# A change to a kernel

A Trainium2 kernel in raw Bass. Each change is traced through the code before it is run; then its result is given, and at the end why.

## The inputs

From the reference program:

~~~python
kernel_name = 'mk_audio_tower_d1_tok_aud1d768_r4_af593a'
~~~

The reference program's inputs, by name, type and shape:

~~~text
x: float32 [4, 120000]
L0_tok_cw0: float32 [128, 1, 10]
L0_tok_cb0: float32 [128]
L0_tok_gw0: float32 [128]
L0_tok_gb0: float32 [128]
L0_tok_cw1: float32 [128, 128, 3]
L0_tok_cb1: float32 [128]
L0_tok_gw1: float32 [128]
L0_tok_gb1: float32 [128]
L0_tok_cw2: float32 [128, 128, 3]
L0_tok_cb2: float32 [128]
L0_tok_gw2: float32 [128]
L0_tok_gb2: float32 [128]
L0_tok_cw3: float32 [128, 128, 3]
L0_tok_cb3: float32 [128]
L0_tok_gw3: float32 [128]
L0_tok_gb3: float32 [128]
L0_tok_cw4: float32 [128, 128, 3]
L0_tok_cb4: float32 [128]
L0_tok_gw4: float32 [128]
L0_tok_gb4: float32 [128]
L0_tok_cw5: float32 [128, 128, 2]
L0_tok_cb5: float32 [128]
L0_tok_gw5: float32 [128]
L0_tok_gb5: float32 [128]
L0_tok_pw: float32 [192, 128]
L0_tok_pb: float32 [192]
L0_attn_W_Q: float32 [12, 192, 64]
L0_attn_b_Q: float32 [12, 64]
L0_attn_W_K: float32 [12, 192, 64]
L0_attn_b_K: float32 [12, 64]
L0_attn_W_V: float32 [12, 192, 64]
L0_attn_b_V: float32 [12, 64]
L0_attn_W_O: float32 [12, 64, 192]
L0_attn_b_O: float32 [192]
L0_ffn_gate_w: float32 [192, 8]
L0_ffn_gate_b: float32 [8]
L0_ffn_w1: float32 [8, 192, 768]
L0_ffn_b1: float32 [8, 768]
L0_ffn_w2: float32 [8, 768, 192]
L0_ffn_b2: float32 [8, 192]
~~~

## The kernel

This version passes the check below. Parts that the changes do not touch are left out, as marked.

~~~python
from contextlib import ExitStack
import numpy as np
import concourse.bass as bass
from concourse import mybir
BATCH, SAMPLES = 4, 120000
COLS, PITCH = 125, 126
ROWS = [192, 96, 48, 24, 12, 6]
CONV_LAYERS, CH, GROUP = 6, 128, 4
TAPS0, STRIDE0 = 10, 5
PER_COL = SAMPLES // COLS
SUB, NBLK = 6, 32
WIN = STRIDE0 * (SUB - 1) + TAPS0
WSCALE = 64.0
BLK_STEP = SUB * STRIDE0
D, HEADS, DH, EXPERTS, FF = 192, 12, 64, 8, 768
D1 = D - 128
PAIRS = HEADS // 2
TOK = ROWS[5] * COLS
SEQ = TOK - 1
# ... lines 20 to 28 left out
SCALE = DH ** -0.5
MASKED = -1.0e5
ACT_ENGINE, DVE_ENGINE = "act", "dve"
# ... lines 32 to 35 left out
def tower_jobs():
    jobs = []
# ... lines 38 to 56 left out
    jobs += [("xtr", (0,), (DVE_ENGINE,)), ("xtr", (1,), (ACT_ENGINE,)), ("xtr", (2,), (DVE_ENGINE,))]
    jobs += [("q", (), (ACT_ENGINE,)), ("k", (), (ACT_ENGINE,)), ("v", (), (ACT_ENGINE,))]
    jobs += [("s", (k,), (ACT_ENGINE,)) for k in range(2)]
    return jobs
PROBS = 3
Z_AT = TT * 128
TILE_ORDER = (0, 4, 1, 5, 2, 3)
STEPS = 2 * TT
def pair_jobs(last):
    jobs = []
    for k in range(STEPS):
        ahead = k + 2
        if ahead < STEPS:
            jobs.append(("s", (ahead,), (ACT_ENGINE,)))
        elif ahead == STEPS + 1 and not last:
            jobs.append(("s", (STEPS,), (ACT_ENGINE,)))
        if k in (TT - 1, TT) and not last:
            jobs.append(("q" if k == TT - 1 else "k", (), (ACT_ENGINE,)))
        jobs.append(("pt", (k,), (DVE_ENGINE, ACT_ENGINE) if TILE_ORDER[k % TT] >= 4 else (DVE_ENGINE,)))
        if k:
            jobs.append(("z", (k - 1,), (ACT_ENGINE,)))
    if not last:
        jobs.append(("s", (STEPS + 1,), (ACT_ENGINE,)))
    jobs.append(("z", (STEPS - 1,), (ACT_ENGINE,)))
    if not last:
        jobs.append(("v", (), (ACT_ENGINE,)))
    jobs.append(("zt", (), (DVE_ENGINE,)))
    return jobs
def samples_jobs():
    return [("xt", (0,), (DVE_ENGINE,)), ("xt", (1,), (DVE_ENGINE,)), ("gram", (), (DVE_ENGINE,)),
            ("taps", (), (DVE_ENGINE,)), ("chan", (), (DVE_ENGINE,)), ("group", (0,), (DVE_ENGINE,))]
def post_jobs():
    jobs = [("wo", (0,), (DVE_ENGINE,)), ("wo", (1,), (DVE_ENGINE,))]
    xt0, xt1, gram, taps, chan, group = samples_jobs()
    jobs += [xt0, xt1, gram, ("tr", (0,), (DVE_ENGINE,)), ("tr", (1,), (ACT_ENGINE,)), taps,
# ... lines 92 to 99 stand in the diff
        POST: post_jobs()}
def ring_length(phase):
    return sum(job[0] != "z" for job in JOBS[phase])
while (ring_length(TOWER) + ring_length(LAST_PAIR) + ring_length(POST)) % 4:
    JOBS[POST].append(("pad", (), (DVE_ENGINE,)))
assert ring_length(SETUP) % 4 == 0 and ring_length(PAIR) % 4 == 0
PHASES = (SETUP, TOWER, PAIR, LAST_PAIR, POST)
def ring_positions(phase):
    positions, r, of_pt = [], 0, {}
    for kind, args, _ in JOBS[phase]:
        if kind == "z":
            positions.append(of_pt[args])
            continue
# ... lines 113 to 117 left out
RING = {f: ring_positions(f) for f in PHASES}
RING0 = {SETUP: 0, TOWER: 0, PAIR: ring_length(TOWER), LAST_PAIR: ring_length(TOWER),
# ... lines 120 to 122 left out
def readers(phase, engine):
    return sum(engine in job[2] for job in JOBS[phase])
# ... lines 125 to 127 left out
COUNTS = {
    "ps_full": tuple(len(JOBS[f]) for f in PHASES),
    "act_freed": tuple(readers(f, ACT_ENGINE) for f in PHASES),
    "dve_freed": tuple(readers(f, DVE_ENGINE) for f in PHASES),
    "x_loaded": (32, 32, 0, 0, 0),
    "var_ready": (1, CONV_LAYERS - 1 + LN_PARTS, 0, 0, 2),
    "rstd_ready": (1, CONV_LAYERS - 1 + LN_PARTS, 0, 0, 2),
# ... lines 135 to 167 left out
def at(sem, phase, k, b=None, pr=None):
    setup, *each = COUNTS[sem]
# ... lines 170 to 182 left out
    for n, (kind, args, who) in enumerate(JOBS[phase]):
        if ACT_ENGINE not in who:
# ... lines 185 to 202 left out
    before = sum(len(NORM_CHUNKS[i]) for i in range(1, layer))
    edge = 0
    for n, rows in enumerate(NORM_CHUNKS[layer]):
# ... lines 206 to 218 left out
def audio_tower(nc, ins, out):
# ... lines 220 to 223 left out
    with ctx:
        def sb(name, shape, dt=fp32):
            return ctx.enter_context(nc.sbuf_tensor(name, shape, dt))
        def sem(name):
            return ctx.enter_context(nc.semaphore(name))
        ident = sb("ident", [128, 128])
        ident_h = sb("ident_h", [128, 128], fp16)
        ident_b = sb("ident_b", [128, 128], bf16)
        causal_b = sb("causal_b", [128, 128], bf16)
        group_avg = sb("group_avg", [128, 128])
        cwt = [None] + [sb(f"cwt{l}", [CH, 2, 2 if l == 5 else 3, CH], fp16) for l in range(1, CONV_LAYERS)]
        cw0t = sb("cw0t", [3 * WIN, SUB, CH], fp16)
# ... lines 236 to 238 left out
        gram = sb("gram", [WIN, WIN + 1])
        tap_sums = sb("tap_sums", [TAPS0, TAPS0 + 1])
        quad = sb("quad", [CH, TAPS0])
        ones_col = sb("ones_col", [128, 1])
        wscale_col = sb("wscale_col", [128, 1])
        carry = sb("carry", [128, 2])
        pwt = sb("pwt", [CH, D])
        channel_par = sb("channel_par", [CH, 3, CONV_LAYERS])
# ... lines 247 to 252 left out
        bqkv = sb("bqkv", [128, 3, PAIRS])
# ... lines 254 to 259 left out
        before = sb("before", [128, 128])
# ... lines 261 to 294 left out
        xa = sb("xa", [PITCH, PER_COL + BLK_STEP + 2])
        xstack = sb("xstack", [PITCH, NBLK, 3 * WIN], fp16)
# ... lines 297 to 344 left out
        assert cursor[0] >= attention_end
# ... lines 346 to 360 left out
        assert cursor[0] <= heads_first
# ... lines 362 to 365 left out
        for _ in range(2):
# ... lines 367 to 373 left out
        assert cursor[0] <= ARENA - EXPERTS * (FF + PAIRS * D + D), cursor[0]
        ps = ctx.enter_context(nc.psum_tensor("ps", [128, 8 * 512], fp32))
        def slot(n):
            return ps[:, (n % 4) * 1024:(n % 4 + 1) * 1024]
        def bank(n, i):
            return ps[:, (n % 4) * 1024 + 512 * i:(n % 4) * 1024 + 512 * i + 512]
# ... lines 380 to 385 stand in the diff
        cw0_stacked = sem("cw0_stacked")
        q_bias_scaled = sem("q_bias_scaled")
        experts_loaded = sem("experts_loaded")
        moe_consts = sem("moe_consts")
        tiles_ready = sem("tiles_ready")
        xtile_loaded = [sem(f"xtile_loaded_{par}") for par in range(2)]
        rest_loaded = [sem(f"rest_loaded_{par}") for par in range(2)]
        scatter_begun = [sem(f"scatter_begun_{par}") for par in range(2)]
        out_scattered = [sem(f"out_scattered_{par}") for par in range(2)]
# ... lines 395 to 401 stand in the diff
            assert at(name, phase, k, 0, 0) > 0, (name, phase, k)
            eng.wait_ge(S[name], at(name, phase, k, b, pr))
        def first_layer_rows(a, piece):
            j, i = piece // 3, piece % 3
            rows = a[:, 24 * j * PITCH:24 * (j + 1) * PITCH].rearrange("p (k m c) -> p m k c", m=SUB, c=PITCH)
            return rows[:, 2 * i:2 * i + 2, :, :]
        def split_views(layer, piece):
            if layer == 0:
                src = stage[:, piece % STAGES, :].rearrange("p (m k c) -> p m k c", m=2, c=PITCH)
                return src, first_layer_rows(hs[0][0], piece), first_layer_rows(hs[0][1], piece)
# ... lines 412 to 418 stand in the diff
                sp.dma_start(dst, src, allow_slow_non_contiguous=True).then_inc(loaded, 16)
                n_dmas[loaded] += 1
# ... lines 421 to 431 stand in the diff
            load(bo_b[:, :], ins["L0_attn_b_O"].partition_broadcast(128))
            load(gate_b[:, :], ins["L0_ffn_gate_b"].partition_broadcast(128))
# ... lines 434 to 443 stand in the diff
                    for buf, rows in ((wqkv0, (0, 128)), (wqkv1[0:D1], (128, D)), (wqkv1[D1:128], (128, D))):
                        if isinstance(pr, int):
                            src = w[pr, rows[0]:rows[1], :, :]
                        else:
                            src = w[bass.ds(pr, 1), rows[0]:rows[1], :, :].rearrange("a d h m -> (a d) h m")
                        sp.dma_start(buf[:, n, :].rearrange("p (h m) -> p h m", h=2), src
                                     ).then_inc(S["w_loaded"], 16)
            def stack_heads(phase, b, pr=None):
                for hh in range(2):
                    if hh == 1 and phase == PAIR:
                        wait(sp, "ps_full", phase, job_index(phase, "s", (STEPS - 1,)) + 1, b, pr)
                    rows = slice(DH * hh, DH * hh + DH)
                    halves = [slice(DH * part, DH * part + DH) for part in range(2)]
                    if hh == 0:
                        wait(sp, "q_split", phase, 1, b, pr)
                    for part in range(2):
                        sp.dma_start(q_stack[halves[part], hh, :], q_parts[rows, part, :]
                                     ).then_inc(S[f"head{hh}_stacked"], 16)
                    if hh == 0:
                        wait(sp, "parts_ready", phase, 1, b, pr)
                    for part in range(2):
                        sp.dma_start(k_stack[halves[part], hh, :, :], k_parts[rows, :, :]
                                     ).then_inc(S[f"head{hh}_stacked"], 16)
            load_pair(0)
            sp.wait_ge(pads_ready, 3)
# ... lines 469 to 484 left out
            def load_experts(some):
                for e in some:
                    sp.dma_start(w1b[0:D1, e, :], ins["L0_ffn_w1"][e, 128:D, :]).then_inc(experts_loaded, 16)
# ... lines 488 to 493 left out
            sp.dma_start(w1b[D1:D1 + 1, :, :], ins["L0_ffn_b1"].unsqueeze(0)).then_inc(experts_loaded, 16)
            sp.dma_start(b2[0:1, :, :], ins["L0_ffn_b2"].unsqueeze(0)).then_inc(experts_loaded, 16)
# ... lines 496 to 500 left out
            wait(sp, "ps_full", LAST_PAIR, len(JOBS[LAST_PAIR]), b)
            for e in range(EXPERTS):
                sp.dma_start(w1a[:, e, :], ins["L0_ffn_w1"][e, 0:128, :]).then_inc(experts_loaded, 16)
            wait(sp, "ends_ready", MOE, 0)
            for e in range(EXPERTS):
                end = sp.value_load(ends[0:1, e:e + 1], min_val=REGION * e, max_val=REGION * e + BATCH * SEQ)
                sp.dma_start(slot_dram[bass.ds(end, 128), :], empty_slot[:, :]).then_inc(slots_cleared, 16)
# ... lines 508 to 510 left out
            def load_x(i, par, first=False):
# ... lines 512 to 514 left out
                sp.dma_start(xtile[par], slot_dram[bass.ds(row_of(j), 128), 0:D]).then_inc(xtile_loaded[par], 16)
            def load_rest(i, par, first=False):
# ... lines 517 to 520 left out
                sp.dma_start(rest[par], slot_dram[bass.ds(row_of(j), 128), D:ROW]).then_inc(rest_loaded[par], 16)
# ... lines 522 to 541 left out
        @block.gpsimd
        def _(pool):
            steps = [0]
            def const(ins_, wait_last=True):
                steps[0] += 1
                ins_.then_inc(consts_ready, 1)
# ... lines 548 to 557 stand in the diff
            const(g.memset(group_avg[:, :], 1.0 / GROUP))
            const(g.affine_select(out=group_avg[:, :], in_=group_avg[:, :], compare_op=ALU.is_ge, fill=0.0,
                                  base=0, pattern=[[-GROUP, 128 // GROUP], [0, GROUP]], channel_multiplier=1))
            const(g.affine_select(out=group_avg[:, :], in_=group_avg[:, :], compare_op=ALU.is_ge, fill=0.0,
                                  base=GROUP - 1, pattern=[[GROUP, 128 // GROUP], [0, GROUP]],
                                  channel_multiplier=-1))
# ... lines 564 to 570 stand in the diff
            const(g.affine_select(out=before[:, :], in_=before[:, :], compare_op=ALU.is_gt, fill=0.0, base=0,
                                  pattern=[[1, 128]], channel_multiplier=-1))
            const(g.memset(segment[:, :, :], 1.0))
            const(g.memset(segment[:, :, 0:1], 0.0))
            for first in (region_first, taken):
                const(g.iota(first[:, :], pattern=[[REGION, EXPERTS]], base=0, channel_multiplier=0,
                             allow_small_or_imprecise_dtypes=True))
            const(g.iota(token_no[:, :], pattern=[[128, TT]], base=0, channel_multiplier=1,
                         allow_small_or_imprecise_dtypes=True))
            const(g.iota(edges[:, :], pattern=[[128, TILES]], base=0, channel_multiplier=0,
                         allow_small_or_imprecise_dtypes=True))
            const(g.iota(tile_ids[:, :], pattern=[[1, 32]], base=0, channel_multiplier=0,
                         allow_small_or_imprecise_dtypes=True))
# ... lines 584 to 595 stand in the diff
                    wait(pool, "ps_full", phase, job_index(phase, "v", ()) + 1, b, pr)
                times = wscale_col[:, :].unsqueeze(2).to_broadcast([128, 3, 128])
                g.tensor_tensor(w0_parts[:, 0, :, :], wqkv0[:, :, :], times, ALU.mult)
                g.tensor_tensor(w1_high[:, :, :], wqkv1[:, :, :], times, ALU.mult)
                g.tensor_tensor(wqkv0[:, :, :], wqkv0[:, :, :], times, ALU.mult)
                g.tensor_tensor(wqkv1[:, :, :], wqkv1[:, :, :], times, ALU.mult).then_inc(S["w_step"], 1)
# ... lines 602 to 605 left out
            def group_rstd(phase, k, b=None):
                wait(pool, "var_ready", phase, k, b)
                g.tensor_tensor(tmp[:, 2:3], tmp[:, 1:2], neg_half[:, 0:1], ALU.pow).then_inc(S["rstd_ready"], 1)
            def split_next(b, pr):
                wait(pool, "head1_stacked", PAIR, 0, b, pr)
                once = ones_col[:, :].to_broadcast([128, TOK])
                for kind, full, parts in (("q", q_full, q_parts), ("k", k_full, k_parts)):
                    wait(pool, "act_freed", PAIR, freed(PAIR, ACT_ENGINE, job_index(PAIR, kind, ())), b, pr)
                    g.tensor_tensor(parts[:, 0, :], full, once, ALU.mult).then_inc(S[f"{kind}_high"], 1)
# ... lines 615 to 626 stand in the diff
                load_samples((b + 1) & (BATCH - 1))
                for n in range(1, CONV_LAYERS):
                    group_rstd(TOWER, n, b)
                for p in range(LN_PARTS):
                    two = slice(2 * p, 2 * p + 2)
                    wait(pool, "var_ready", TOWER, CONV_LAYERS + p, b)
# ... lines 633 to 640 left out
                group_rstd(POST, 2, b)
                wait(pool, "slots_ready", POST, 1, b)
                g.tensor_tensor(carry[:, 0:1], ones_col[:, :], ones_col[:, :], ALU.mult
                                ).then_inc(S["scatters_begun"], 1)
                for t in range(TT):
                    rows = SEQ - 128 * (TT - 1) if t == TT - 1 else 128
                    pool.indirect_dma_start(out=slot_dram,
                                            out_offset=bass.IndirectOffsetOnAxis(ap=slots[0:rows, t:t + 1], axis=0),
                                            in_=token_rows[0:rows, t, :], in_offset=None
                                            ).then_inc(S["scattered"], 16)
                wait(pool, "scattered", POST, 16 * TT, b)
                g.tensor_tensor(carry[:, 1:2], ones_col[:, :], ones_col[:, :], ALU.mult).then_inc(S["rows_free"], 1)
            wait(pool, "ps_full", MOE, 0)
            wait(pool, "rows_free", MOE, 0)
            steps[0] = 0
            def moe_const(ins_):
                steps[0] += 1
                ins_.then_inc(moe_consts, 1)
                pool.wait_ge(moe_consts, steps[0])
# ... lines 660 to 678 left out
        def _(act):
            a = nc.scalar
            def jobs_of(phase):
                for n in ACT_ORDER[phase]:
                    kind, args, who = JOBS[phase][n]
                    yield slot_of(phase, n), n, kind, args
            for g, n, kind, args in jobs_of(SETUP):
                wait(act, "ps_full", SETUP, n + 1)
                if kind == "cw0t":
                    src = bank(g, 0).bitcast(fp16)[0:3 * WIN, 0:SUB * CH].rearrange("p (m c) -> p m c", m=SUB)
                    a.activation(cw0f[:, :], bank(g, 1)[0:TAPS0, 0:CH], ACT.Copy)
                    a.activation(cw0t[:, :, :], src, ACT.Copy).then_inc(S["act_freed"], 1)
                elif kind == "pwt":
                    a.activation(pwt[:, :], bank(g, 0)[:, 0:D], ACT.Copy).then_inc(S["act_freed"], 1)
# ... lines 693 to 710 left out
            def attention_job(phase, g, n, kind, args, b, pr=None):
# ... lines 712 to 751 left out
                else:
                    assert kind == "z"
                    (k,) = args
                    i, hh = TILE_ORDER[k % TT], k // TT
# ... lines 756 to 759 left out
            act.wait_ge(params_loaded, 16 * n_dmas[params_loaded])
            act.wait_ge(q_bias_scaled, 1)
            with act.Fori(0, BATCH) as b:
                layer = 0
                for g, n, kind, args in jobs_of(TOWER):
                    if kind == "conv":
# ... lines 766 to 769 left out
                        rows = cut[0]
# ... lines 771 to 829 left out
        def _(dve):
            v = nc.vector
            state = {"phase": SETUP, "n": 0, "b": None, "pr": None}
# ... lines 833 to 836 left out
                ins_.then_inc(S["dve_step"], 1)
                dve.wait_ge(S["dve_step"], at("dve_step", state["phase"], state["n"], state["b"], state["pr"]))
            def carry_wait():
                v.memset(spare[:, 3:4], 0.0)
            def leave():
                index = PHASES.index(state["phase"])
# ... lines 843 to 856 stand in the diff
                o = STRIDE0 * m
                last = v.tensor_copy(cw0pad[:, m, o:o + TAPS0], cw0s[:, :])
            step(last)
            for m in range(SUB):
                o = STRIDE0 * m
                v.tensor_copy(cw0pad[:, m, WIN + o:WIN + o + TAPS0], cw0pad[:, m, o:o + TAPS0])
# ... lines 863 to 873 stand in the diff
                v.scalar_tensor_tensor(out=cwt[l][:, 1, :, :], in0=src, scalar=WSCALE, in1=cwt[l][:, 0, :, :],
                                       op0=ALU.mult, op1=ALU.subtract).then_inc(S["dve_freed"], 1)
            def group_stats(layer, pieces, b):
                step(last_bn[0])
                carry_wait()
                step(v.bn_aggr(mv[:, :], bn[:, 0:pieces, :].rearrange("p n s -> p (n s)")))
                step(v.tensor_tensor(ms[:, 0:1], mv[:, 0:1], channel_par[:, 0, layer:layer + 1], ALU.add))
                v.scalar_tensor_tensor(out=ms[:, 1:2], in0=ms[:, 0:1], scalar=ms[:, 0:1], in1=mv[:, 1:2],
                                       op0=ALU.mult, op1=ALU.add).then_inc(S["channel_stats"], 1)
            def group_affine(phase, layer, g, n, b=None):
# ... lines 884 to 886 left out
                dve.wait_ge(S["dve_freed"], at("dve_freed", phase, freed(phase, DVE_ENGINE, n), b))
                step(v.scalar_tensor_tensor(out=tmp[:, 0:1], in0=gm[:, 0:1], scalar=gm[:, 0:1], in1=gm[:, 1:2],
                                            op0=ALU.mult, op1=ALU.subtract))
                v.tensor_scalar(tmp[:, 1:2], tmp[:, 0:1], -1.0, EPS, ALU.mult, ALU.add
                                ).then_inc(S["var_ready"], 1)
                step(v.tensor_tensor(tmp[:, 3:4], channel_par[:, 0, layer:layer + 1], gm[:, 0:1], ALU.subtract))
                wait(dve, "rstd_ready", phase, {SETUP: 1, TOWER: layer, POST: 2}[phase], b)
                scale = affine[:, 0:1] if layer else tmp[:, 0:1]
                step(v.tensor_tensor(scale, tmp[:, 2:3], channel_par[:, 1, layer:layer + 1], ALU.mult))
                if layer == 0:
                    v.tensor_scalar(affine[:, 0:1], scale, 1.0 / WSCALE, None, ALU.mult)
                v.scalar_tensor_tensor(out=affine[:, 1:2], in0=tmp[:, 3:4], scalar=scale,
                                       in1=channel_par[:, 2, layer:layer + 1], op0=ALU.mult, op1=ALU.add
# ... lines 900 to 931 left out
            def scaled_part(p, b):
                two = slice(2 * p, 2 * p + 2)
                wait(dve, "rstd_ready", TOWER, CONV_LAYERS + p, b)
                v.scalar_tensor_tensor(out=lnb[:, two], in0=lnmv[:, two, 0], scalar=-1.0, in1=lnr[:, two],
                                       op0=ALU.mult, op1=ALU.mult).then_inc(S["ln_scaled"], 1)
# ... lines 937 to 973 left out
            def attention_job(phase, n, kind, args, b, pr=None):
                g = slot_of(phase, n)
                wait(dve, "ps_full", phase, n + 1, b, pr)
                if kind in ("q", "k"):
                    wait(dve, "act_freed", phase, freed(phase, ACT_ENGINE, n), b, pr)
# ... lines 979 to 1003 left out
            def split_samples(phase, b=None):
                wait(dve, "x_loaded", phase, 32 if phase == SETUP else 0, b)
                main = xa[:, 0:PER_COL].rearrange("p (n k) -> p n k", k=BLK_STEP)
                tail = xa[:, BLK_STEP:BLK_STEP + PER_COL].rearrange("p (n k) -> p n k", k=BLK_STEP)[:, :, 0:WIN - BLK_STEP]
                v.tensor_copy(xstack[:, :, 0:BLK_STEP], main)
                step(v.tensor_copy(xstack[:, :, BLK_STEP:WIN], tail))
                v.tensor_tensor(xstack[:, :, WIN:WIN + BLK_STEP], main, xstack[:, :, 0:BLK_STEP], ALU.subtract)
                v.tensor_tensor(xstack[:, :, WIN + BLK_STEP:2 * WIN], tail, xstack[:, :, BLK_STEP:WIN], ALU.subtract)
                v.tensor_copy(xstack[:, :, 2 * WIN:3 * WIN], xstack[:, :, 0:WIN]).then_inc(S["x_split"], 1)
            def samples_job(phase, n, b=None):
                kind, args, _ = JOBS[phase][n]
# ... lines 1015 to 1022 left out
                elif kind in ("gram", "taps"):
                    wait(dve, "ps_full", phase, n + 1, b)
                    dst, m = (gram, WIN) if kind == "gram" else (tap_sums, TAPS0)
                    v.tensor_copy(dst[:, 0:m], bank(g, 0)[0:m, 0:m])
                    v.tensor_copy(dst[:, m:m + 1], bank(g, 1)[0:m, 0:1]).then_inc(S["dve_freed"], 1)
                elif kind == "chan":
                    wait(dve, "ps_full", phase, n + 1, b)
                    count = float(COLS * ROWS[0] - 1)
                    bias = channel_par[:, 0, 0:1]
                    v.tensor_scalar(ms[:, 0:1], bank(g, 0)[:, TAPS0:TAPS0 + 1], 1.0 / count, bias, ALU.mult,
                                    ALU.add)
                    v.tensor_tensor(quad[:, :], bank(g, 0)[:, 0:TAPS0], cw0n[:, :], ALU.mult
                                    ).then_inc(S["dve_freed"], 1)
                    dve.wait_ge(S["dve_freed"], at("dve_freed", phase, freed(phase, DVE_ENGINE, n), b))
                    step(v.reduce_sum(mv[:, 0:1], quad[:, :], AX.X))
                    step(v.scalar_tensor_tensor(out=tmp[:, 0:1], in0=ms[:, 0:1], scalar=2.0, in1=bias,
                                                op0=ALU.mult, op1=ALU.subtract))
                    step(v.tensor_tensor(tmp[:, 1:2], tmp[:, 0:1], bias, ALU.mult))
                    v.scalar_tensor_tensor(out=ms[:, 1:2], in0=mv[:, 0:1], scalar=1.0 / count,
                                           in1=tmp[:, 1:2], op0=ALU.mult, op1=ALU.add
                                           ).then_inc(S["channel_stats"], 1)
# ... lines 1044 to 1058 stand in the diff
                    if kind == "conv0":
                        if (24 * args[0], args[1]) == (FIRST_OVER_ROWS, 0):
                            wait(dve, "rows_free", TOWER, 0, b)
                        wait(dve, "act_freed", TOWER, freed(TOWER, ACT_ENGINE, n), b)
                        split((0, 3 * args[0] + args[1]), b)
                    elif kind == "group":
# ... lines 1065 to 1068 left out
                        if 1 <= layer <= 4:
                            r = 0
                            for c, rows in enumerate(NORM_CHUNKS[layer]):
                                wait(dve, "norm_done", TOWER, norm_chunk_of(layer, r), b)
                                split((layer, c), b)
                                r += rows
# ... lines 1075 to 1077 left out
                    elif kind == "conv":
# ... lines 1079 to 1082 left out
                        wait(dve, "act_freed", TOWER, freed(TOWER, ACT_ENGINE, n), b)
                        rows = ys[layer].rearrange("p (r c) -> p r c", c=PITCH)
                        for c in cut:
                            if r + c == ROWS[layer]:
                                v.bn_stats(bn[:, pieces, :], rows[:, r:r + c - 1, 0:COLS])
                                last_bn[0] = v.bn_stats(bn[:, pieces + 1, :], rows[:, r + c - 1, 0:COLS - 1])
                                pieces += 2
                            else:
                                last_bn[0] = v.bn_stats(bn[:, pieces, :], rows[:, r:r + c, 0:COLS])
                                pieces += 1
                            r += c
                    elif kind == "embed":
# ... lines 1095 to 1105 left out
                        dve.wait_ge(S["dve_freed"], at("dve_freed", TOWER, freed(TOWER, DVE_ENGINE, n), b))
# ... lines 1107 to 1139 left out
                for n, (kind, args, who) in enumerate(JOBS[POST]):
# ... lines 1141 to 1147 left out
                    if kind == "wo":
                        take_token_rows(g, args[0], lambda i, k, m: h[0:m, i, :] if k == 1 else h[:, i:i + 2, :])
                        dve.wait_ge(S["dve_freed"], at("dve_freed", POST, freed(POST, DVE_ENGINE, n), b))
# ... lines 1151 to 1159 left out
                    elif kind == "gate":
# ... lines 1161 to 1165 left out
                        dve.wait_ge(S["dve_freed"], at("dve_freed", POST, freed(POST, DVE_ENGINE, n), b))
# ... lines 1167 to 1177 left out
                    elif kind == "rank":
# ... lines 1179 to 1182 left out
                        dve.wait_ge(S["dve_freed"], at("dve_freed", POST, freed(POST, DVE_ENGINE, n), b))
# ... lines 1184 to 1255 left out
        def _(pe):
            t = nc.tensor
            def slot_free(phase, n, b=None, pr=None):
                if phase in (PAIR, LAST_PAIR):
# ... lines 1260 to 1262 left out
                    jobs = [m for m, position in enumerate(RING[of]) if position == r]
# ... lines 1264 to 1284 left out
            def samples_job(phase, n, b=None):
                kind, args, _ = JOBS[phase][n]
# ... lines 1287 to 1290 left out
                if kind == "xt":
                    if args[0] == 0:
                        wait(pe, "x_split", phase, 2 if phase == SETUP else 1, b)
                    half = NBLK // 2
                    for i in range(half):
                        dst = bank(g, i // 8).bitcast(fp16)[0:3 * WIN, (i % 8) * PITCH:(i % 8 + 1) * PITCH]
                        last = t.transpose(dst, xstack[:, half * args[0] + i, :], ident_h[0:PITCH, 0:PITCH])
                elif kind == "gram":
                    for k in range(NBLK - 1):
                        x = xa[0:COLS, BLK_STEP * k:BLK_STEP * k + WIN]
                        flags = dict(start=k == 0, stop=k == NBLK - 2)
                        t.matmul(bank(g, 0)[0:WIN, 0:WIN], x, x, **flags)
                        last = t.matmul(bank(g, 1)[0:WIN, 0:1], x, ones_col[0:COLS, :], **flags)
                elif kind == "taps":
                    wait(pe, "dve_freed", phase, freed(phase, DVE_ENGINE, before(n)), b)
                    carry_wait(g)
                    for m in range(SUB):
                        o = STRIDE0 * m
                        flags = dict(start=m == 0, stop=False)
                        pick_ = ident[0:WIN, o:o + TAPS0]
                        t.matmul(bank(g, 0)[0:TAPS0, 0:TAPS0], pick_, gram[:, o:o + TAPS0], **flags)
                        t.matmul(bank(g, 1)[0:TAPS0, 0:1], pick_, gram[:, WIN:WIN + 1], **flags)
                    for m in range(SUB):
                        o = BLK_STEP * (NBLK - 1) + STRIDE0 * m
                        cols = COLS - 1 if m == SUB - 1 else COLS
                        flags = dict(start=False, stop=m == SUB - 1)
                        x = xa[0:cols, o:o + TAPS0]
                        t.matmul(bank(g, 0)[0:TAPS0, 0:TAPS0], x, x, **flags)
                        last = t.matmul(bank(g, 1)[0:TAPS0, 0:1], x, ones_col[0:cols, :], **flags)
                elif kind == "chan":
                    wait(pe, "dve_freed", phase, freed(phase, DVE_ENGINE, before(n)), b)
                    last = t.matmul(bank(g, 0)[:, 0:TAPS0 + 1], cw0f[:, :], tap_sums[:, :], start=True, stop=True)
                else:
                    assert kind == "group"
# ... lines 1325 to 1335 stand in the diff
                    continue
                if kind == "cwt":
                    (l,) = args
                    taps = 2 if l == 5 else 3
                    w = cwn[l].rearrange("p (i k) -> p k i", k=taps)
                    for k in range(taps):
                        last = t.transpose(bank(n, 0)[:, k * CH:(k + 1) * CH], w[:, k, :], ident[:, :])
                elif kind == "cw0t":
                    pe.wait_ge(cw0_stacked, 1)
                    dst = bank(n, 0).bitcast(fp16)
                    t.transpose(bank(n, 1)[0:TAPS0, 0:CH], cw0n[:, :], ident[:, :])
                    for m in range(SUB):
                        last = t.transpose(dst[0:3 * WIN, m * CH:(m + 1) * CH], cw0pad[:, m, :], ident_h[:, :])
                elif kind == "pwt":
                    t.transpose(bank(n, 0)[:, 0:128], pwn[:, 0, :], ident[:, :])
                    last = t.transpose(bank(n, 0)[:, 128:D], pwn[0:D1, 1, :], ident[0:D1, 0:D1])
                else:
                    last = t.transpose(bank(n, 0)[:, 0:128], ident[:, :], ident[:, :])
                last.then_inc(S["ps_full"], 1)
            def token_transposes(g, part):
                for i in range(TT):
                    m = tile_rows(i)
                    if part == 0:
                        last = t.transpose(slot(g)[:, 128 * i:128 * i + m], xn[0:m, i, 0:128], ident[0:m, 0:m])
                    else:
                        last = t.transpose(slot(g)[0:D1, 128 * i:128 * i + m], xn[0:m, i, 128:D], ident[0:m, 0:m])
# ... lines 1362 to 1367 left out
            def attention_job(phase, n, kind, args, b, pr=None):
# ... lines 1369 to 1371 left out
                if kind in ("q", "k"):
                    if kind == "q":
                        wait(pe, "w_split", phase, 0, b, pr)
                    if kind == "q" and phase == TOWER:
                        keep_busy(g, 3)
                        wait(pe, "dve_freed", TOWER, freed(TOWER, DVE_ENGINE, n - 1), b)
                        wait(pe, "act_freed", TOWER, freed(TOWER, ACT_ENGINE, n - 1), b)
# ... lines 1379 to 1392 left out
                elif kind == "s":
                    (k,) = args
                    i, hh = TILE_ORDER[k % TT], k % STEPS // TT
# ... lines 1396 to 1409 left out
                    for lo in range(0, end, 512):
                        hi = min(lo + 512, end)
                        diagonal = lo <= 128 * i < hi
                        for a, (q, keys) in enumerate(terms):
                            last = t.matmul(slot(g)[0:m, lo:hi], q, keys[:, lo:hi], start=a == 0,
                                            stop=a == len(terms) - 1 and not diagonal)
                        if diagonal:
                            last = t.matmul(slot(g)[0:m, 128 * i:end], ident_b[0:m, 0:m], causal_b[0:m, 0:m],
                                            start=False, stop=True)
                elif kind == "pt":
# ... lines 1420 to 1423 left out
                    for c in range(i + 1):
                        kk = tile_rows(c)
                        last = t.transpose(slot(g)[0:kk, 128 * c:128 * c + m],
                                           prob[k % PROBS][0:m, 128 * c:128 * c + kk], ident[0:m, 0:m])
                elif kind == "z":
                    (k,) = args
                    i, hh = TILE_ORDER[k % TT], k // TT
# ... lines 1431 to 1434 left out
                    wait(pe, "dve_freed", phase, freed(phase, DVE_ENGINE, done), b, pr)
                    if i >= 4:
                        wait(pe, "act_freed", phase, freed(phase, ACT_ENGINE, done), b, pr)
                    for c in range(i + 1):
                        kk = tile_rows(c)
                        last = t.matmul(slot(g)[0:m, Z_AT:Z_AT + DH], probt[k % 2][0:kk, c, 0:m],
                                        vt[0:kk, c, DH * hh:DH * hh + DH], start=c == 0, stop=c == i)
                else:
                    assert kind == "zt"
                    done = job_index(phase, "z", (STEPS - 1,))
                    wait(pe, "act_freed", phase, freed(phase, ACT_ENGINE, done), b, pr)
                    for i in range(TT):
# ... lines 1447 to 1453 stand in the diff
                    if kind in ("q", "k", "v", "s"):
                        attention_job(TOWER, n, kind, args, b)
                        continue
                    slot_free(TOWER, n, b)
                    if kind == "conv0":
                        j, i = args
                        for k in range(2):
                            last = t.matmul(bank(g, k)[:, 0:4 * PITCH], cw0t[:, 2 * i + k, :],
                                            xt[:, 4 * j:4 * j + 4, :].rearrange("p k c -> p (k c)"),
                                            start=True, stop=True)
                    elif kind == "group":
# ... lines 1465 to 1467 left out
                    elif kind == "conv":
# ... lines 1469 to 1471 left out
                        taps = 2 if layer == 5 else 3
                        parts = [a.rearrange("p (r c) -> p r c", c=PITCH) for a in hs[layer - 1]]
                        terms = [(tap, w, 0) for tap in range(taps) for w in (0, 1)]
                        terms += [(tap, 0, 1) for tap in range(taps)]
                        for k, c in enumerate(cut):
                            need = 2 * (r + c) - 2 + taps - 1
# ... lines 1478 to 1482 left out
                            for tap, w, x in terms:
# ... lines 1484 to 1486 left out
                                last = t.matmul(bank(g, k)[:, 0:c * PITCH].rearrange("p (r c) -> p r c", c=PITCH),
                                                cwt[layer][:, w, tap, :], parts[x][:, f:f + 2 * c - 1:2, :],
                                                start=(tap, w, x) == terms[0], stop=(tap, w, x) == terms[-1])
                            r += c
                    elif kind == "embed":
# ... lines 1492 to 1495 left out
                        for q, i in enumerate((2 * args[0], 2 * args[0] + 1)):
                            m = tile_rows(i)
                            last = t.matmul(bank(g, 0)[0:m, q * D:(q + 1) * D],
                                            h5t[:, 128 * i:128 * i + m], pwt[:, :], start=True, stop=True)
                    else:
                        assert kind == "xtr"
# ... lines 1502 to 1506 left out
                        for i in range(TT):
                            m = tile_rows(i)
                            last = t.transpose(bank(g, 0).bitcast(fp16)[:, 128 * i:128 * i + m],
                                               xn_operand[args[0]][0:m, i, :], ident_h[0:m, 0:m])
                    last.then_inc(S["ps_full"], 1)
                with pe.Fori(0, PAIRS - 1) as pr:
                    for n, (kind, args, who) in enumerate(JOBS[PAIR]):
                        attention_job(PAIR, n, kind, args, b, pr)
                for n, (kind, args, who) in enumerate(JOBS[LAST_PAIR]):
                    attention_job(LAST_PAIR, n, kind, args, b)
                for n, (kind, args, who) in enumerate(JOBS[POST]):
                    g = slot_of(POST, n)
                    if (kind, args) != ("tr", (1,)):
                        slot_free(POST, n, b)
                    if (kind, args) == ("tr", (0,)):
                        slot_free(POST, n + 1, b)
                    if kind in ("xt", "gram", "taps", "chan", "group"):
# ... lines 1524 to 1529 stand in the diff
                            for a in range(PAIRS):
                                last = t.matmul(bank(g, q // 2)[0:m, (q % 2) * D:(q % 2 + 1) * D],
                                                zt[:, a, 128 * i:128 * i + m], wo[:, a, :], start=a == 0,
                                                stop=a == PAIRS - 1)
                    elif kind == "tr":
# ... lines 1535 to 1537 left out
                    elif kind == "gate":
                        wait(pe, "dve_freed", POST, freed(POST, DVE_ENGINE, job_index(POST, "tr", (0,))), b)
                        wait(pe, "act_freed", POST, freed(POST, ACT_ENGINE, job_index(POST, "tr", (1,))), b)
# ... lines 1541 to 1550 left out
                    else:
                        last = t.transpose(bank(g, 0)[:, 0:128], ident[:, :], ident[:, :])
# ... lines 1553 to 1557 left out
            def make_xt(i, par):
                pe.wait_ge(xtile_loaded[par], i * 16 + 16)
                t.transpose(bank(0, par)[:, 0:128], xtile[par][:, 0:128], ident[:, :])
                t.transpose(bank(0, par)[0:D1, 128:256], xtile[par][:, 128:D], ident[:, :]).then_inc(xt_full, 1)
# ... lines 1562 to 1626 left out
    arrays, args = {}, {}
# ... lines 1628 to 1630 left out
        args[name] = nc.dram_tensor(f"in_{name}", a.shape, mybir.dt.from_np(a.dtype), kind="ExternalInput").ap()
# ... lines 1632 to 1635 left out
~~~

## The check

Each version is built for the chip and then run in the instruction-level simulator with its race detector on. The run must end, and the outputs must be finite and agree with the reference within bounds. A version can fail by a data race, a semaphore race, a deadlock, NaN or inf, wrong values, a read of memory that it has not written, or a refusal by the build. The simulator fills memory that was never written with NaN and refuses most reads of bytes that still belong to an earlier tile.

## Change 1, to the kernel above

~~~diff
--- before.py
+++ after.py
@@ -92,8 +92,10 @@
              chan, ("gate", (), (DVE_ENGINE,)), group, ("rank", (), (DVE_ENGINE,))]
     return jobs
 def setup_jobs():
-    jobs = [("cwt", (l,), (DVE_ENGINE,)) for l in range(1, CONV_LAYERS)]
-    jobs += [("cw0t", (), (ACT_ENGINE,)), ("pwt", (), (ACT_ENGINE,))] + samples_jobs()
+    xt0, xt1, gram, taps, chan, group = samples_jobs()
+    cwt = [None] + [("cwt", (l,), (DVE_ENGINE,)) for l in range(1, CONV_LAYERS)]
+    jobs = [cwt[1], cwt[2], cwt[3], ("cw0t", (), (ACT_ENGINE,)), gram, xt0, taps, chan, xt1, group,
+            ("pwt", (), (ACT_ENGINE,)), cwt[4], cwt[5]]
     return jobs + [("pad", (), (ACT_ENGINE,))] * (-len(jobs) % 4)
 SETUP, TOWER, PAIR, LAST_PAIR, POST, MOE = range(6)
 JOBS = {SETUP: setup_jobs(), TOWER: tower_jobs(), PAIR: pair_jobs(False), LAST_PAIR: pair_jobs(True),
@@ -380,6 +382,7 @@
         S = {name: sem(name) for name in COUNTS}
         consts_ready = sem("consts_ready")
         weights_loaded = sem("weights_loaded")
+        first_loaded = sem("first_loaded")
         params_loaded = sem("params_loaded")
         slots_cleared = sem("slots_cleared")
         pads_ready = sem("pads_ready")
@@ -395,7 +398,9 @@
         xt_full, hid_full, hidt_full, y_full = sem("xt_full"), sem("hid_full"), sem("hidt_full"), sem("y_full")
         xt_taken, hid_taken, y_taken = sem("xt_taken"), sem("hid_taken"), sem("y_taken")
         hidt_taken_dve, hidt_taken_act = sem("hidt_taken_dve"), sem("hidt_taken_act")
-        N_CONSTS = 26
+        WARM_CONSTS, FIRST_CONSTS = 2, 5
+        N_PADS = 6
+        N_CONSTS = 27
         N_MOE_CONSTS = 2
         block = ctx.enter_context(nc.Block())
         def wait(eng, name, phase, k, b=None, pr=None):
@@ -412,7 +417,7 @@
             r = sum(NORM_CHUNKS[layer][:piece])
             cut = slice(r * PITCH, (r + NORM_CHUNKS[layer][piece]) * PITCH)
             return ys[layer][:, cut], hs[layer][0][:, cut], hs[layer][1][:, cut]
-        n_dmas = {weights_loaded: 0, params_loaded: 0}
+        n_dmas = {weights_loaded: 0, first_loaded: 0, params_loaded: 0}
         @block.sync
         def _(sp):
             def load(dst, src, loaded=params_loaded):
@@ -421,11 +426,17 @@
             def col(a):
                 return a.rearrange("(p a) -> p a", a=1)
             load(cw0n[:, :], ins["L0_tok_cw0"].rearrange("o i k -> o (i k)"), weights_loaded)
+            for n, name in enumerate(("cb", "gw", "gb")):
+                load(channel_par[:, n, 0:1], col(ins[f"L0_tok_{name}0"]), first_loaded)
             for l in range(1, CONV_LAYERS):
                 load(cwn[l], ins[f"L0_tok_cw{l}"].rearrange("o i k -> o (i k)"), weights_loaded)
             load(pwn[:, 0, :], ins["L0_tok_pw"][0:128, :], weights_loaded)
             load(pwn[0:D1, 1, :], ins["L0_tok_pw"][128:D, :], weights_loaded)
-            for l in range(CONV_LAYERS):
+            for n, name in enumerate("QKV"):
+                for hh in range(2):
+                    load(bqkv[DH * hh:DH * hh + DH, n, :],
+                         ins[f"L0_attn_b_{name}"].rearrange("(a h) m -> h m a", h=2)[hh, :, :], first_loaded)
+            for l in range(1, CONV_LAYERS):
                 for n, name in enumerate(("cb", "gw", "gb")):
                     load(channel_par[:, n, l:l + 1], col(ins[f"L0_tok_{name}{l}"]))
             load(pb_b[:, :], ins["L0_tok_pb"].partition_broadcast(128))
@@ -434,10 +445,6 @@
             load(gw0[:, :], ins["L0_ffn_gate_w"][0:128, :])
             load(gw1[:, :], ins["L0_ffn_gate_w"][128:D, :])
             load(wo[:, :, :], ins["L0_attn_W_O"].rearrange("(a h) m d -> (h m) a d", h=2))
-            for n, name in enumerate("QKV"):
-                for hh in range(2):
-                    load(bqkv[DH * hh:DH * hh + DH, n, :],
-                         ins[f"L0_attn_b_{name}"].rearrange("(a h) m -> h m a", h=2)[hh, :, :])
             def load_pair(pr):
                 for n, name in enumerate("QKV"):
                     w = ins[f"L0_attn_W_{name}"].rearrange("(a h) d m -> a d h m", h=2)
@@ -548,10 +555,27 @@
                 if wait_last:
                     pool.wait_ge(consts_ready, steps[0])
             g = nc.gpsimd
-            for m in (ident, ident_h, ident_b):
+            def identity(m):
                 const(g.memset(m[:, :], 0.0))
                 const(g.affine_select(out=m[:, :], in_=m[:, :], compare_op=ALU.not_equal, fill=1.0, base=0,
                                       pattern=[[-1, 128]], channel_multiplier=1))
+            def load_samples(b):
+                x = ins["x"][b:b + 1, :] if isinstance(b, int) else ins["x"][bass.ds(b, 1), :]
+                rows = x.rearrange("a (p n) -> (a p) n", n=PER_COL)
+                pool.dma_start(xa[0:COLS, 0:PER_COL], rows).then_inc(S["x_loaded"], 16)
+                pool.dma_start(xa[0:COLS - 1, PER_COL:PER_COL + STRIDE0], rows[1:COLS, 0:STRIDE0]
+                               ).then_inc(S["x_loaded"], 16)
+            identity(ident_h)
+            assert steps[0] == WARM_CONSTS
+            g.tensor_tensor(carry[:, 1:2], ident_h[:, 0:1], ident_h[:, 0:1], ALU.mult).then_inc(S["rows_free"], 1)
+            pool.wait_ge(S["rows_free"], 1)
+            pool.wait_ge(S["x_split"], 1)
+            load_samples(0)
+            identity(ident)
+            const(g.memset(ones_col[:, :], 1.0))
+            assert steps[0] == FIRST_CONSTS
+            const(g.memset(xstack[:, :, :], 0.0))
+            identity(ident_b)
             const(g.memset(causal_b[:, :], 0.0))
             const(g.affine_select(out=causal_b[:, :], in_=causal_b[:, :], compare_op=ALU.is_ge, fill=MASKED,
                                   base=0, pattern=[[-1, 128]], channel_multiplier=1))
@@ -564,7 +588,6 @@
             const(g.iota(prefer[:, :], pattern=[[-1, EXPERTS]], base=EXPERTS, channel_multiplier=0,
                          allow_small_or_imprecise_dtypes=True))
             const(g.memset(neg_half[:, :], -0.5))
-            const(g.memset(ones_col[:, :], 1.0))
             const(g.memset(wscale_col[:, :], WSCALE))
             const(g.memset(ones[:, :], 1.0))
             const(g.memset(before[:, :], 1.0))
@@ -584,12 +607,6 @@
             const(g.iota(tile_firsts[:, :], pattern=[[128, 32]], base=0, channel_multiplier=0,
                          allow_small_or_imprecise_dtypes=True))
             assert steps[0] == N_CONSTS
-            def load_samples(b):
-                x = ins["x"][b:b + 1, :] if isinstance(b, int) else ins["x"][bass.ds(b, 1), :]
-                rows = x.rearrange("a (p n) -> (a p) n", n=PER_COL)
-                pool.dma_start(xa[0:COLS, 0:PER_COL], rows).then_inc(S["x_loaded"], 16)
-                pool.dma_start(xa[0:COLS - 1, PER_COL:PER_COL + STRIDE0], rows[1:COLS, 0:STRIDE0]
-                               ).then_inc(S["x_loaded"], 16)
             def split_weights(phase, b=None, pr=None):
                 wait(pool, "w_loaded", phase, 144 if phase == SETUP else 0, b, pr)
                 if phase != SETUP:
@@ -615,12 +632,8 @@
                     wait(pool, f"{kind}_high", PAIR, 1, b, pr)
                     last = g.tensor_tensor(parts[:, 1, :], full, parts[:, 0, :], ALU.subtract)
                     last.then_inc(S["q_split" if kind == "q" else "parts_ready"], 1)
-            g.tensor_tensor(carry[:, 1:2], ones_col[:, :], ones_col[:, :], ALU.mult).then_inc(S["rows_free"], 1)
-            pool.wait_ge(S["rows_free"], 1)
-            pool.wait_ge(S["x_split"], 1)
-            load_samples(0)
+            group_rstd(SETUP, 1)
             split_weights(SETUP)
-            group_rstd(SETUP, 1)
             with pool.Fori(0, BATCH) as b:
                 wait(pool, "x_split", TOWER, 0, b)
                 wait(pool, "ps_full", TOWER, 0, b)
@@ -843,14 +856,13 @@
                 assert state["n"] == COUNTS["dve_step"][index], (index, state["n"])
             v.memset(xa[:, :], 0.0).then_inc(S["x_split"], 1)
             v.memset(cw0pad, 0.0).then_inc(pads_ready, 1)
-            v.memset(xstack[:, :, :], 0.0).then_inc(pads_ready, 1)
             v.memset(empty_slot[:, 0:2 * D], 0.0)
             v.memset(empty_slot[:, 2 * D:ROW].bitcast(i32), NO_TOKEN).then_inc(pads_ready, 1)
             v.memset(onehot[:, :, :], 0.0).then_inc(pads_ready, 1)
             v.memset(logits[:, :, :], 0.0).then_inc(pads_ready, 1)
             v.memset(lnmv[:, :, :], 0.0).then_inc(pads_ready, 1)
             v.memset(w1_low[D1:128, :, :], 0.0).then_inc(pads_ready, 1)
-            dve.wait_ge(pads_ready, 7)
+            dve.wait_ge(pads_ready, N_PADS)
             dve.wait_ge(weights_loaded, 16 * n_dmas[weights_loaded])
             step(v.tensor_scalar(cw0s[:, :], cw0n[:, :], WSCALE, None, ALU.mult))
             for m in range(SUB):
@@ -863,11 +875,8 @@
                 last = v.tensor_tensor(cw0pad[:, m, 2 * WIN + o:2 * WIN + o + TAPS0], cw0s[:, :],
                                        cw0pad[:, m, o:o + TAPS0], ALU.subtract)
             last.then_inc(cw0_stacked, 1)
-            for n, (kind, args, who) in enumerate(JOBS[SETUP]):
-                if kind != "cwt":
-                    continue
+            def scale_weights(n, l):
                 wait(dve, "ps_full", SETUP, n + 1)
-                (l,) = args
                 taps = 2 if l == 5 else 3
                 src = bank(n, 0)[:, 0:taps * CH].rearrange("p (k c) -> p k c", k=taps)
                 step(v.tensor_scalar(cwt[l][:, 0, :, :], src, WSCALE, None, ALU.mult))
@@ -1044,15 +1053,21 @@
                 else:
                     assert (kind, args) == ("group", (0,))
                     group_affine(phase, 0, g, n, b)
-            split_samples(SETUP)
-            dve.wait_ge(params_loaded, 16 * n_dmas[params_loaded])
-            v.tensor_scalar(bqkv[:, 0, :], bqkv[:, 0, :], SCALE, None, ALU.mult).then_inc(q_bias_scaled, 1)
             for n, (kind, args, who) in enumerate(JOBS[SETUP]):
+                if kind == "cwt":
+                    scale_weights(n, args[0])
+                if (kind, args) == ("cwt", (1,)):
+                    dve.wait_ge(consts_ready, FIRST_CONSTS + 1)
+                    split_samples(SETUP)
+                if kind == "taps":
+                    dve.wait_ge(first_loaded, 16 * n_dmas[first_loaded])
+                    v.tensor_scalar(bqkv[:, 0, :], bqkv[:, 0, :], SCALE, None, ALU.mult).then_inc(q_bias_scaled, 1)
                 if kind in ("xt", "gram", "taps", "chan", "group"):
                     samples_job(SETUP, n)
             leave()
             with dve.Fori(0, BATCH) as b:
                 enter(TOWER, b)
+                dve.wait_ge(params_loaded, 16 * n_dmas[params_loaded])
                 pieces = 0
                 for n, (kind, args, who) in enumerate(JOBS[TOWER]):
                     g = n
@@ -1325,11 +1340,18 @@
                     wait(pe, "channel_stats", phase, 1, b)
                     last = t.matmul(bank(g, 0)[:, 0:2], group_avg[:, :], ms[:, :], start=True, stop=True)
                 last.then_inc(S["ps_full"], 1)
-            pe.wait_ge(consts_ready, N_CONSTS)
+            pe.wait_ge(consts_ready, WARM_CONSTS)
+            for _ in range(48):
+                t.matmul(bank(3, 1)[:, 0:128], ident_h[:, :], ident_h[:, :], start=True, stop=True)
+            pe.wait_ge(consts_ready, FIRST_CONSTS)
             pe.wait_ge(weights_loaded, 16 * n_dmas[weights_loaded])
             for n, (kind, args, who) in enumerate(JOBS[SETUP]):
                 slot_free(SETUP, n)
                 if kind in ("xt", "gram", "taps", "chan", "group"):
+                    if kind == "gram":
+                        wait(pe, "x_loaded", SETUP, 32)
+                    if kind == "group":
+                        pe.wait_ge(consts_ready, N_CONSTS)
                     if kind == "chan":
                         wait(pe, "act_freed", SETUP, freed(SETUP, ACT_ENGINE, job_index(SETUP, "cw0t", ())))
                     samples_job(SETUP, n)
@@ -1447,7 +1469,6 @@
                         m = tile_rows(i)
                         last = t.transpose(slot(g)[:, 128 * i:128 * i + m], z[0:m, i, :], ident[0:m, 0:m])
                 last.then_inc(S["ps_full"], 1)
-            pe.wait_ge(params_loaded, 16 * n_dmas[params_loaded])
             with pe.Fori(0, BATCH) as b:
                 for n, (kind, args, who) in enumerate(JOBS[TOWER]):
                     g = n
@@ -1524,6 +1545,7 @@
                         samples_job(POST, n, b)
                         continue
                     if kind == "wo":
+                        pe.wait_ge(params_loaded, 16 * n_dmas[params_loaded])
                         tiles = range(4) if args[0] == 0 else range(4, TT)
                         for q, i in enumerate(tiles):
                             m = tile_rows(i)
~~~

### Trace

1. The diff, hunk by hunk.
- `setup_jobs`: new order of the SETUP jobs, so PSUM slots and `ps_full`/`dve_freed` indices change.
- New semaphore `first_loaded`; `N_PADS` 6; `N_CONSTS` 27; `WARM_CONSTS` 2, `FIRST_CONSTS` 5.
- SP: layer 0 `channel_par` and all `bqkv` loads move to `first_loaded`.
- Pool: `ident_h` first, then the `carry`/`rows_free` step, `load_samples(0)`, `ident`, `ones_col`, and the `xstack` memset. `group_rstd(SETUP, 1)` now precedes `split_weights(SETUP)`.
- DVE: the `xstack` memset goes; `scale_weights`, `split_samples` and the `bqkv` scaling enter the job loop; the `params_loaded` wait moves to the batch loop.
- PE: 48 warm matmuls into `bank(3, 1)`, staged constant waits, an `x_loaded` wait at `gram`, and `params_loaded` waited at `wo`.

2. Job list. n=0,1,2 are cwt1..3, 3 cw0t, 4 gram, 5 xt0, 6 taps, 7 chan, 8 xt1, 9 group, 10 pwt, 11 cwt4, 12 cwt5. That is 13 jobs; `-13 % 4` adds 3 ACT pads, giving 16. `ring_length(SETUP) % 4 == 0` holds. DVE readers are 11 and ACT readers 5, as before.

3. Constants. `identity(ident_h)` gives 2, matching `WARM_CONSTS`. `ident` gives 4 and `ones_col` 5, matching `FIRST_CONSTS`. `xstack` is 6. The old total was 26; `ones_col` and the identities only moved, and `xstack` adds one: 27. Each `const` as printed waits for its own count, so the affine_select never overlaps its memset.

4. Pads. DVE increments are `cw0pad` 1, `empty_slot` 2, `onehot` 3, `logits` 4, `lnmv` 5, `w1_low` 6. Does `sp.wait_ge(pads_ready, 3)` still cover its data? It formerly meant `cw0pad`, `xstack`, `empty_slot`. Three now means `cw0pad`, `empty_slot`, `onehot`; only `xstack` has left, and its printed users are DVE and PE. `empty_slot` is covered. Closed.

5. Is `xa` safe? DVE clears it with `x_split` 1; Pool waits `x_split` 1 before both DMAs. DVE splits under `x_loaded` 32 and PE gram waits `wait(pe, "x_loaded", SETUP, 32)`. Two DMAs of 16 make exactly 32, so this is the full count, as the Trainium skill's DMA page demands. Gram reads to column 900+35=935, taps to 930+25+10=965 = 960+5; both are inside the loaded or cleared range.

6. Is `xstack` cleared before being split? Pool's memset is constant 6 and DVE waits `FIRST_CONSTS + 1` = 6 before `split_samples`. PE xt0 waits `x_split` 2. Closed. The Pool memset has SBUF output only, so it is legal.

7. The Pool `carry` product now reads `ident_h[:, 0:1]`, fp16, finished because constant 2 was waited. Output is finite fp32. In the printed code `carry` serves as a token whose value nobody uses. `rows_free` still rises by one. Legal.

8. Warm matmuls. `ident_h` is complete at `consts_ready` 2. `bank(3, 1)` is slot 3; its first user is n=3, the cw0t transpose into `bank(n, 1)[0:TAPS0, 0:CH]`. Both are PE writes, and the Trainium skill's TensorE page states that matmuls start and complete in program order. ACT reads only after `ps_full` 4. 128 fp32 columns fit a bank, and each has start=True. Closed.

9. Deadlock walk. DVE: `x_split` 1, pads, weights, `cw0_stacked`, then `ps_full` 1. PE needs constants 5; Pool needs only `x_split` 1, so it goes on. PE does cwt1. DVE scales it, waits constant 6 and `x_loaded` 32, then splits. PE does cwt2, cwt3, and cw0t (stacked already). Gram at n=4 wants slot 0 back from cwt1. xt0 wants slot 1 from cwt2 and `x_split` 2. DVE takes cwt2, cwt3, gram, xt0 in order. The `taps` step waits `first_loaded`, which depends on SP loads issued before any SP wait that is printed. No cycle.

10. taps on PE: `before(n)` is in omitted lines. If it returns n-1 or the previous samples job, that is xt0, `dve_freed` 5, which follows gram's 4; if it returned gram, 4 also covers `gram`. Every one of those readings is sound. chan's predecessor is taps under any of them. DVE's chan waits `ps_full` 8, then xt1 at n=8 and group at n=9 follow. PE's group waits `channel_stats`, issued by DVE before xt1. No cycle.

11. PE `carry_wait(g)` in taps is omitted. Could it read a constant later than 5? The deciding line is not printed; the Pool constants among the printed PE operands up to taps are `ident`, `ident_h`, `ones_col`, and `xstack` behind `x_split` 2. Nothing printed shows a fault.

12. Later constants. `group_avg` is read at group after `pe.wait_ge(consts_ready, N_CONSTS)`. `neg_half` is Pool's own and waited. Any DVE and ACT readers of constants from TOWER on stand behind `ps_full` values that follow that wait. Closed.

13. `first_loaded`: 3 + 6 = 9 DMAs, 144. DVE waits the whole count at taps, before chan reads `channel_par[:, 0, 0:1]` and before group reads rows 1 and 2. `bqkv` is scaled after the same wait; ACT waits `q_bias_scaled`. Layers 1..5 write other columns, so they do not touch column 0. Closed.

14. PE without `params_loaded` before TOWER: its printed TOWER operands include `cw0t`, `xt`, `cwt`, `hs`, `h5t`, `pwt`, `xn_operand`, attention tiles; no printed one is a params DMA destination. `wo`, `gw0`, `gw1` are read in POST from the `wo` job on, where the wait stands. DVE waits at the top of TOWER, ACT already waits. Closed.

15. Does PE see `xt`, `cwt4`, `cwt5`, `pwt` before TOWER? Slot reuse: n=13 waits group (n=9), which follows xt1; n=14 waits pwt on ACT; n=15 waits cwt4; TOWER's first job waits n=12, cwt5, `dve_freed` 11. This takes `slot_free` to wait on the job four ring positions back, which the ring requires. Closed.

16. DVE steps. `state["n"]` rises in program order and the number of `step` calls is unchanged, so the `leave` assertion holds. In `scale_weights`, `step` separates the write of `cwt[l][:, 0]` from its reader. xt1 sits between chan and group without touching `ms`, `tmp` or `mv` in its role as the copy into `xt`.

17. Pool order: `group_rstd(SETUP, 1)` needs `var_ready` from DVE group; that needs PE group and all 27 constants, already done. It needs nothing from `split_weights`. PE first waits `w_split` at TOWER's q. No cycle.

18. Lifetimes. cwt4, cwt5 and pwt are now transposed after DVE writes `xt`. Would `xt` share bytes with `cwn[4]`, `cwn[5]` or `pwn`? The allocations of `xt` and `cwn` are omitted, so this stays undecided. `xstack`, `gram` and `tap_sums` are separate `sb` tensors. `split_weights` was not ordered against those transposes before, and is now later, so it brings no new overlap.

19. Weighing: no printed line gives a race, cycle or unwritten read. The riskiest new access is DVE's split into `xstack` after Pool's memset, closed by `dve.wait_ge(consts_ready, FIRST_CONSTS + 1)`. The remaining doubt is the unseen `xt`/`cwn` placement and PE `carry_wait`. The forecast is a pass.

Verdict before the run: it passes the check (chance of passing: 80 in 100).

### Result

The version passed the check. It also gave the right result on a Trainium2 chip.

## Why change 1 passed

A near version failed with a semaphore race:

~~~text
SemaphoreRace: Pool (I-813) waits for semaphore $139 pads_ready >= 1, which can be met by DVE (I-1881) (incremented it to 1) and also by Pool (I-811) (incremented it to 7): on hardware the wait may pass after either.
~~~

From that version to this one:

~~~diff
--- before.py
+++ after.py
@@ -400,5 +400,6 @@
         hidt_taken_dve, hidt_taken_act = sem("hidt_taken_dve"), sem("hidt_taken_act")
         WARM_CONSTS, FIRST_CONSTS = 2, 5
-        N_CONSTS = 26
+        N_PADS = 6
+        N_CONSTS = 27
         N_MOE_CONSTS = 2
         block = ctx.enter_context(nc.Block())
@@ -574,6 +575,5 @@
             const(g.memset(ones_col[:, :], 1.0))
             assert steps[0] == FIRST_CONSTS
-            g.memset(xstack[:, :, :], 0.0).then_inc(pads_ready, 1)
-            pool.wait_ge(pads_ready, 1)
+            const(g.memset(xstack[:, :, :], 0.0))
             identity(ident_b)
             const(g.memset(causal_b[:, :], 0.0))
@@ -863,5 +863,5 @@
             v.memset(lnmv[:, :, :], 0.0).then_inc(pads_ready, 1)
             v.memset(w1_low[D1:128, :, :], 0.0).then_inc(pads_ready, 1)
-            dve.wait_ge(pads_ready, 7)
+            dve.wait_ge(pads_ready, N_PADS)
             dve.wait_ge(weights_loaded, 16 * n_dmas[weights_loaded])
             step(v.tensor_scalar(cw0s[:, :], cw0n[:, :], WSCALE, None, ALU.mult))
@@ -1058,4 +1058,5 @@
                     scale_weights(n, args[0])
                 if (kind, args) == ("cwt", (1,)):
+                    dve.wait_ge(consts_ready, FIRST_CONSTS + 1)
                     split_samples(SETUP)
                 if kind == "taps":
~~~

The place most easily broken is the `xstack` clear, which moves from DVE to Pool while its consumer, `split_samples`, stays on DVE. In the near version Pool's clear incremented `pads_ready`, the semaphore DVE raises for its own six clears, and Pool then waited `pads_ready >= 1`. The message states the rule: DVE's increment to 1 or Pool's increment (to 7) could meet that wait, so on hardware it may pass after either.

This version writes `const(g.memset(xstack[:, :, :], 0.0))`. Every printed `consts_ready` increment comes from Pool, and each printed `const` call waits for its own count, so the value 6 means that the clear has finished. DVE takes it with `dve.wait_ge(consts_ready, FIRST_CONSTS + 1)` before splitting. `pads_ready` is left with six increments, all DVE's, so `N_PADS` = 6 and the wait of 3 on SP each have one source. `N_CONSTS` rises from 26 to 27 for the added constant.

The new DVE wait is needed because dropping the clear from `pads_ready` also removes it from the old DVE wait of 7. In the near version that wait needed all seven increments and so covered the data; the fault reported was the ambiguous wait on Pool. Whether that ambiguity would corrupt anything on a chip was not run.

The trace in hindsight. The forecast was right. Step 6 decided the data handover and step 3 the counts: 2, 4, 5, 6, then 27. Step 4 lists six DVE increments, but no step states that `pads_ready` and `consts_ready` now each have a single incrementing engine, which is what `pads_ready` lacked in the near version.

Step 18 is partly false: "cwt4, cwt5 and pwt are now transposed after DVE writes `xt`". That is ordered for the xt0 copy, through `channel_stats`. The xt1 copy is ordered only before cwt5 (n=12 reuses the slot of n=8); pwt and cwt4 reuse the slots of n=6 and n=7.

Steps 10, 11, 14, 15, 16 and 18 lean on left-out lines. The pass settles for the simulator, and the correct result supports for the chip, the doubts about `carry_wait` and the `xt`/`cwn` placement.

To carry over. When an initialising write moves to another engine, check that every increment of the semaphore it increments, its own included, is ordered after each wait that does not count it, or after the increments which that wait counts, and that the consumer is still ordered after the write (here by a new wait) while every total on the old and new semaphores is recounted.
